# A change to a kernel

A Trainium2 kernel in raw Bass for eight cores. Each change is traced through the code before it is run; then its result is given, and at the end why.

## The kernel

This version passes the check below. Parts that the changes do not touch are left out, as marked.

~~~python
import math
from contextlib import ExitStack
import numpy as np
import concourse.bass as bass
from concourse import mybir
F32 = mybir.dt.float32
F32R = mybir.dt.float32r
BF16 = mybir.dt.bfloat16
I32 = mybir.dt.int32
ALU = mybir.AluOpType
ACT = mybir.ActivationFunctionType
AX = mybir.AxisListType
P = 128
CORES = 8
GROUP = 512
SLOTS = 80
SLOT_BASE = 1024.0
BLK = 32
NB = P // BLK
EPS = 1e-5
HALF = 0.5
OPC_ADD, ALU_LO, OP_START, NIB_A = 25, 16, 10, 0
IN_OP = OP_START + OPC_ADD
X_OP = 80 + OPC_ADD
FIELDS, NIB = 4, 16
RESULT = 100
OUT_LO, RES_END = 128, 192
DELTA = 2 * NIB + 1
NFEAT = 9
PIPE_ROWS = 2 * NFEAT
KF = 64
MAGIC = 1.5 * 2.0 ** 23
C_IDENT, C_TRI, C_NTRI, C_SLOT, C_NIBW, C_HOT, C_VAR, C_ROW, C_END = np.cumsum(
    [0, P, P, P, SLOTS, FIELDS * NIB, NIB, 8, 1]).tolist()
F_MAIN, F_MAIN_REM, F_REM_MAIN, F_REM, F_W3, F_B3, F_END = np.cumsum([0, 2 * P, 2 * BLK, 2 * P, P, 3 * BLK, 1]).tolist()
def position_table(seq_len, d_model):
    position = np.arange(seq_len, dtype=np.float32)[:, None]
    div_term = np.exp(np.arange(0, d_model, 2, dtype=np.float32) * (-math.log(10000.0) / d_model))
    pe = np.zeros((seq_len, d_model), dtype=np.float32)
    pe[:, 0::2] = np.sin(position * div_term)
    pe[:, 1::2] = np.cos(position * div_term)
    return pe
def constants(pe, batch):
    k = np.zeros((P, C_END), np.float32)
    i = np.arange(P)
    k[:, C_IDENT:C_TRI] = np.eye(P)
    k[:, C_TRI:C_NTRI] = i[:, None] <= i[None, :]
    k[:, C_NTRI:C_SLOT] = -(i[:, None] >= i[None, :]).astype(np.float32)
    k[:, C_SLOT:C_NIBW] = SLOT_BASE + np.arange(SLOTS)
    k[:, C_NIBW:C_HOT] = np.tile(NIB - np.arange(NIB), FIELDS)
    k[:, C_HOT:C_VAR] = np.arange(NIB)
    wide = pe.astype(np.float64)
    k[:, C_VAR:C_ROW] = wide.var(axis=1).reshape(8, P).T
    k[:, C_ROW] = i < batch
    return k
def after(eng, sem, count):
    if count > 0:
        eng.wait_ge(sem, count)
def vit_layer(nc, x_rep, x_nat, bw, lam, consts, peT_in, pe, wc, cls, ffn, wf, out):
    BATCH, D = out.shape[0], out.shape[2]
    TOK = out.shape[1] - 1
    NS = P
    F = x_nat.shape[1]
    GT = GROUP
    TPG = GT // P
    TILES = TOK // P
    G = BATCH * TOK // GT
    HALVES = TILES // TPG
    DC = D // P
    RG = NS + BLK
    WARM, WARM_MORE = 7, 3
    assert D == 512 and F <= BLK - 1 and TILES == 2 * TPG
    def tiles(g):
        return TPG + 1 if g == 1 else TPG
    def tile0(g):
        return TPG * ((g - 1) // BATCH)
    def h_index(g, c):
        return c if g == 1 else 1 + TPG * (g - 1) + c
# ... lines 79 to 82 left out
    PASSES = G + len(more)
    STORES = G + 3
    ctx = ExitStack()
    with ctx:
        def sb(name, shape, dt=F32):
            return ctx.enter_context(nc.sbuf_tensor(name, shape, dt))
        def sem(name):
            return ctx.enter_context(nc.semaphore(name))
        BW = sb("BW", [P, DC, RG])
        W4T = sb("W4T", [P, DC, NB, BLK])
        lam_sb = sb("lam_sb", [P, 2 + NS + TILES])
        t_col = lam_sb[:, 2 + NS:]
        log_decay = sb("log_decay", [P, 2 + NS])
        k_sb = sb("k_sb", [P, C_END])
        ident, tri = k_sb[:, C_IDENT:C_TRI], k_sb[:, C_TRI:C_NTRI]
        slot_no, hot = k_sb[:, C_SLOT:C_NIBW], k_sb[:, C_HOT:C_VAR]
        nib_w = k_sb[:, C_NIBW:C_HOT]
        var_pe = k_sb[:, C_VAR:C_ROW]
        row_mask = k_sb[:, C_ROW:C_END]
        ntri_bf = sb("ntri_bf", [P, P], BF16)
        ones_bf = sb("ones_bf", [P, P], BF16)
        mean_ones = sb("mean_ones", [P, P])
        ones5 = sb("ones5", [P, TPG + 1])
# ... lines 106 to 108 left out
        pe_u = sb("pe_u", [P, TILES, RG])
        wc_sb = sb("wc_sb", [P, 2 * D])
        W4, CT = wc_sb[:, 0:D], wc_sb[:, D:2 * D]
        w_x = sb("w_x", [P, D], F32R)
        w_mean = sb("w_mean", [P, BLK])
        r_x = sb("r_x", [P, RG], F32R)
        t_row = sb("t_row", [P, TOK])
        decayT = sb("decayT", [P, TOK])
        inv_decay = sb("inv_decay", [P, TILES, NS])
        cls_sb = sb("cls_sb", [P, D + DC])
        cls_st, cls_mv, cls_ve, cls_sd = (sb(n, [P, w]) for n, w in (("cls_st", 6), ("cls_mv", 2), ("cls_ve", 1), ("cls_sd", 1)))
        root_of_one = sb("root_of_one", [P, 1])
        cls_r = sb("cls_r", [P, 4])
        clsT = sb("clsT", [P, DC])
        carry_cls = sb("carry_cls", [P, 1])
# ... lines 124 to 134 left out
        xT = sb("xT", [P, G, GT], F32R)
        x_in = sb("x_in", [P, G, TPG, F])
        q_prod = sb("q_prod", [P, TPG, F])
        q_sum, ve1, sd1 = sb("q_sum", [P, TPG]), sb("ve1", [P, TPG]), sb("sd1", [P, TPG])
        rs1 = sb("rs1", [P, 4, TPG])
        state_in = sb("state_in", [P, 2, TPG, NS])
        carry = sb("carry", [P, G, TPG])
        stateT = sb("stateT", [P, 2, GT])
        ALL = 1 + TPG * G
        h1 = sb("h1", [P, ALL, D])
        o_sb = sb("o_sb", [P, ALL, D])
        h_sum, h_neg, h_sq = (sb(n, [P, ALL]) for n in ("h_sum", "h_neg", "h_sq"))
        ve2, sd2, thr = (sb(n, [P, TPG + 1]) for n in ("ve2", "sd2", "thr"))
# ... lines 148 to 152 left out
        marks, both = sb("marks", [P, TPG + 1, 3]), sb("both", [P, TPG + 1, 2])
# ... lines 154 to 173 left out
        bank = [ctx.enter_context(nc.psum_tensor(f"bank{n}", [P, 512], F32)) for n in range(8)]
        ps_scan = bank[2]
# ... lines 176 to 181 left out
        ld_peT = [sem(f"ld_peT{n}") for n in range(TILES // 2)]
        ld_pe = [sem(f"ld_pe{n}") for n in range(TILES // 2)]
        ld_xr = [sem(f"ld_xr{n}") for n in range(3)]
        ld_xn = [sem(f"ld_xn{n}") for n in range(3)]
        ones_ready, w_mean_ready, w_mean_sum, w_centred, r_ready, r_part, r_split = (
            sem(n) for n in ("ones_ready", "w_mean_ready", "w_mean_sum", "w_centred", "r_ready", "r_part", "r_split"))
        lam_exp, ld_step, clip_done, decay_exp, inv_ready, t_ready = (
            sem(n) for n in ("lam_exp", "ld_step", "clip_done", "decay_exp", "inv_ready", "t_ready"))
        cls_step, cls_root, clsT_ready, cls_state, cls_ready = (
            sem(n) for n in ("cls_step", "cls_root", "clsT_ready", "cls_state", "cls_ready"))
        pe_proj, pe_copied = sem("pe_proj"), sem("pe_copied")
        w_hi, w_split, wf_hi, wf_split, rows_zeroed, bf_ready = (
            sem(n) for n in ("w_hi", "w_split", "wf_hi", "wf_split", "rows_zeroed", "bf_ready"))
        first_hi, first_split, x_hi, x_split, u_ready, w_doubled = (
            sem(n) for n in ("first_hi", "first_split", "x_hi", "x_split", "u_ready", "w_doubled"))
        var_summed, var_shifted, ve1_ready, sd1_ready = (sem(n) for n in ("var_summed", "var_shifted", "ve1_ready", "sd1_ready"))
        root1 = [sem(f"root1_{n}") for n in range(4)]
        state_scaled, scan_ready, carry_ready, stateT_ready = (
            sem(n) for n in ("state_scaled", "scan_ready", "carry_ready", "stateT_ready"))
        h_ready, h_added, h_centre, h_squared, ve2_ready, sd2_ready, scale_done, o_scaled = (
            sem(n) for n in ("h_ready", "h_added", "h_centre", "h_squared", "ve2_ready", "sd2_ready", "scale_done", "o_scaled"))
        root2 = [sem(f"root2_{n}") for n in range(4)]
        thr_step, thr_ready, marks_done, row_masked, both_done, masks_done, active_done, sum_done = (
            sem(n) for n in ("thr_step", "thr_ready", "marks_done", "row_masked", "both_done", "masks_done", "active_done", "sum_done"))
        hits_done, max_done, nib_done, op_step, op_done, op_hi, op_split, feat_done, rows_ready = (
# ... lines 207 to 218 left out
        def u_tile(c):
            return bank[0][:, c * RG:(c + 1) * RG] if c < TPG - 1 else bank[1][:, 0:RG]
        def ps_pe(k):
            return bank[(3 if k < TPG else 5) + k % 2][:, 0:RG]
        def own(g):
            return slice(h_index(g, 0), h_index(g, 0) + tiles(g))
        def rows_of(g):
            first = 1 + P * tile0(g)
            return out[(g - 1) % BATCH, first:first + GT, :].rearrange("(c p) d -> p c d", p=P)
        @block.sync
        def _(sp):
            def load_x(part, groups):
                a, b = groups
                sp.dma_start(xr[:, a:b, :], x_rep[:, a * GT:b * GT].rearrange("p (g n) -> p g n", n=GT)
                             ).then_inc(ld_xr[part], 16)
                sp.dma_start(x_in[:, a:b, :, :],
                             x_nat[a * GT:b * GT, :].rearrange("(g c p) f -> p g c f", p=P, c=TPG)).then_inc(ld_xn[part], 16)
            def load_peT(n):
                sp.dma_start(peT[:, 2 * n:2 * n + 2, :, :], peT_in[:, 2 * n:2 * n + 2, :, :]).then_inc(ld_peT[n], 16)
            def load_pe(n):
                sp.dma_start(pe_sb[:, 2 * n:2 * n + 2, :],
                             pe[2 * P * n:2 * P * (n + 1), :].rearrange("(c p) d -> p c d", p=P)).then_inc(ld_pe[n], 16)
            sp.dma_start(lam_sb[:, :], lam).then_inc(ld_lam, 16)
            sp.dma_start(BW[:, :, :], bw).then_inc(ld_bw, 16)
            load_peT(0)
            sp.dma_start(xr[:, 0, :], x_rep[:, 0:GT]).then_inc(ld_xr[0], 16)
            load_peT(1)
            sp.dma_start(k_sb[:, :], consts).then_inc(ld_k, 16)
            sp.dma_start(x_in[:, 0, :, :], x_nat[0:GT, :].rearrange("(c p) f -> p c f", p=P)).then_inc(ld_xn[0], 16)
            sp.dma_start(cls_sb[:, :], cls).then_inc(ld_cls, 16)
            sp.dma_start(wc_sb[:, :], wc).then_inc(ld_wc, 16)
            load_pe(0)
            load_x(1, (1, 2))
            load_peT(2)
            load_pe(1)
            sp.dma_start(wf_sb[:, :, :], wf).then_inc(ld_wf, 16)
            load_peT(3)
            sp.dma_start(ffn_sb[:, :], ffn).then_inc(ld_ffn, 16)
            load_pe(2)
            load_pe(3)
            load_x(2, (2, G))
            for g in range(1, G):
                sp.wait_ge(o_done, g)
                sp.dma_start(rows_of(g), o_sb[:, h_index(g, 0):h_index(g, TPG), :]).then_inc(o_stored, 16)
                if g == 1:
                    sp.dma_start(out[:, 0, :], o_sb[0:BATCH, TPG, :]).then_inc(o_stored, 16)
            sp.wait_ge(o_scaled, G)
            mine = slice(h_index(G, 0), h_index(G, TPG))
            for cols in (slice(0, OUT_LO), slice(RES_END, D)):
                sp.dma_start(rows_of(G)[:, :, cols], o_sb[:, mine, cols]).then_inc(o_stored, 16)
            sp.wait_ge(o_done, G)
            sp.dma_start(rows_of(G)[:, :, OUT_LO:RES_END], o_sb[:, mine, OUT_LO:RES_END]).then_inc(o_stored, 16)
            sp.wait_ge(o_stored, 16 * STORES)
            sp.wait_ge(over_ready, 1)
            again = sp.value_load(over_flag[0:1, 0:1], min_val=0, max_val=1)
            with sp.If(again > 0):
                sp.wait_ge(o_done, PASSES)
                for g in range(1, G + 1):
                    sp.dma_start(rows_of(g)[:, :, OUT_LO:RES_END],
                                 o_sb[:, h_index(g, 0):h_index(g, TPG), OUT_LO:RES_END]).then_inc(o_restored, 16)
                sp.dma_start(out[:, 0, :], o_sb[0:BATCH, TPG, :]).then_inc(o_restored, 16)
                sp.wait_ge(o_restored, 16 * (G + 1))
            sp.nop()
        @block.gpsimd
        def _(pool):
            g_ = nc.gpsimd
            g_.iota(t_row[:, :], pattern=[[1, TOK]], base=1, channel_multiplier=0,
                    allow_small_or_imprecise_dtypes=True).then_inc(t_ready, 1)
            g_.memset(ones_bf[:, :], 1.0)
            pool.wait_ge(ld_bw, 16)
            g_.tensor_copy(BW2[:, :, 0:NS], BW[:, :, 0:NS])
            g_.tensor_scalar(BW2[:, :, NS:RG], BW[:, :, NS:RG], 2.0, None, ALU.mult).then_inc(w_doubled, 1)
            g_.memset(feat_rows[:, :, :].bitcast(F32), 0.0).then_inc(rows_zeroed, 1)
            pool.wait_ge(rows_zeroed, 1)
            def split_x(g):
                pool.wait_ge(ld_xr[min(g - 1, 2)], 16)
                g_.tensor_scalar(xT[:, g - 1, :], xr[:, g - 1, :], 1.0, None, ALU.mult).then_inc(x_hi, 1)
                pool.wait_ge(x_hi, g - 1)
                g_.tensor_tensor(xT[64:P, g - 1, :], xr[64:P, g - 1, :], xT[64:P, g - 1, :].bitcast(F32), ALU.subtract
                                 ).then_inc(x_split, 1)
                pool.wait_ge(x_split, g - 1)
            split_x(2)
            pool.wait_ge(ld_k, 16)
            g_.tensor_copy(ntri_bf[:, :], k_sb[:, C_NTRI:C_SLOT]).then_inc(bf_ready, 1)
            pool.wait_ge(bf_ready, 1)
            pool.wait_ge(wf_hi, 1)
            r = slice(BLK, KF)
            g_.tensor_tensor(w_feat[r, :, :], wf_sb[r, :, :], w_feat[r, :, :].bitcast(F32), ALU.subtract).then_inc(wf_split, 1)
            pool.wait_ge(wf_split, 1)
            for g in range(1, G + 1):
                if g + 2 <= G:
                    split_x(g + 2)
                nt, T, mine = tiles(g), slice(0, tiles(g)), own(g)
                pool.wait_ge(root2[3], g)
                g_.tensor_scalar(out_scale[:, mine], rs2[:, 3, T], 1.0, None, ALU.add)
                g_.tensor_tensor(out_bias[:, mine], h_neg[:, mine], rs2[:, 3, T], ALU.mult).then_inc(scale_done, 1)
                g_.tensor_tensor(op_c[:, T, :], h1[:, mine, X_OP:X_OP + 2], h_neg[:, mine].unsqueeze(2).to_broadcast([P, nt, 2]), ALU.add
                                 ).then_inc(op_step, 1)
                pool.wait_ge(op_step, g)
                g_.tensor_tensor(op_y[:, T, :], op_c[:, T, :], rs2[:, 3, T].unsqueeze(2).to_broadcast([P, nt, 2]), ALU.mult
                                 ).then_inc(op_done, 1)
                pool.wait_ge(op_done, g)
                after(pool, rows_ready, g - 1)
                g_.tensor_copy(feat[:, T, 4:8:2], op_y[:, T, :]).then_inc(op_hi, 1)
                pool.wait_ge(op_hi, g)
                g_.tensor_tensor(feat[:, T, 5:8:2], op_y[:, T, :], feat[:, T, 4:8:2].bitcast(F32), ALU.subtract).then_inc(op_split, 1)
                if g < G:
                    pool.wait_ge(slot_done, g)
                    after(pool, gather_ready, g - 2)
                    after(pool, selT_ready, g - 2)
                    for c in range(nt):
                        ins = g_.tensor_scalar(sel[:, g % 2, c, :], slot_no, slot_of[:, h_index(g, c):h_index(g, c) + 1], None, ALU.is_equal)
                    ins.then_inc(sel_ready, 1)
        @block.scalar
        def _(act):
            a = nc.scalar
            act.wait_ge(ld_lam, 16)
            a.activation(lam_sb[:, 0:2 + NS], lam_sb[:, 0:2 + NS], ACT.Exp).then_inc(lam_exp, 1)
            for n in range(HALVES):
                mine = slice(TPG * n, TPG * (n + 1))
                act.wait_ge(clip_done, 2 * n + 1)
                a.activation(inv_decay[:, mine, :], inv_decay[:, mine, :], ACT.Exp, scale=-1.0).then_inc(decay_exp, 1)
                act.wait_ge(clip_done, 2 * n + 2)
                a.activation(decayT[:, GT * n:GT * (n + 1)], decayT[:, GT * n:GT * (n + 1)], ACT.Exp).then_inc(decay_exp, 1)
                if n == 0:
                    act.wait_ge(ld_xr[0], 16)
                    a.copy(xT[:, 0, :], xr[:, 0, :]).then_inc(first_hi, 1)
            def copy_pe(k):
                act.wait_ge(pe_proj, k + 1)
                a.copy(pe_u[:, k, :], ps_pe(k)).then_inc(pe_copied, 1)
            def sqrt1(g):
                act.wait_ge(ve1_ready, g)
                a.activation(sd1[:, :], ve1[:, :], ACT.Sqrt).then_inc(sd1_ready, 1)
            def sqrt2(g):
                act.wait_ge(ve2_ready, g)
                a.activation(sd2[:, 0:tiles(g)], ve2[:, 0:tiles(g)], ACT.Sqrt).then_inc(sd2_ready, 1)
            def square(g, c):
                i = h_index(g, c)
                act.wait_ge(h_added, i + 1)
                a.activation(o_sb[:, i, :], h1[:, i, :], ACT.Square, bias=h_sum[:, i:i + 1], scale=-float(D), accum_out=h_sq[:, i:i + 1]
                             ).then_inc(h_squared, 1)
# ... lines 360 to 374 left out
            def hidden1(n):
                act.wait_ge(l1_ready, n)
                a.activation(hid1[:, 0:4, :], ps_hid, ACT.Relu).then_inc(relu1, 1)
                act.wait_ge(l1_rem_ready, n)
                a.activation(hid1[:, 4, :], ps_c[:, 0:SLOTS], ACT.Relu).then_inc(relu1_rem, 1)
            def copy_selT(n):
                act.wait_ge(selT_ready, n)
                after(act, spread_ready, n - 1)
                a.copy(selT[:, 0:TPG, :], ps_sel[0:SLOTS, :].rearrange("p (c t) -> p c t", t=P)).then_inc(selT_copied, 1)
            def hidden2(n):
                act.wait_ge(l2_ready, n)
                after(act, y3_parts, n - 1)
                a.activation(hid2[:, :, :], ps_hid[:, 0:3, :], ACT.Relu).then_inc(relu2, 1)
            def bias_y3(n):
                act.wait_ge(ld_ffn, 16)
                act.wait_ge(y3_parts, n)
                after(act, y3_ready, n - 1)
                a.activation(y3[:, :], ps_c[0:3 * BLK, 0:SLOTS], ACT.Identity, bias=b3).then_inc(y3_biased, 1)
# ... lines 393 to 460 left out
        def _(dve):
            v = nc.vector
            v.memset(mean_ones[:, :], 1.0 / D).then_inc(ones_ready, 1)
            v.memset(ones5[:, :], 1.0)
            v.memset(feat[:, :, NFEAT - 1:NFEAT].bitcast(F32), 1.0)
            dve.wait_ge(lam_exp, 1)
            v.tensor_scalar(log_decay[:, :], lam_sb[:, 0:2 + NS], lam_sb[:, 1:2], -1.0, ALU.mult, ALU.mult).then_inc(ld_step, 1)
            dve.wait_ge(ld_step, 1)
            v.tensor_scalar(log_decay[:, :], log_decay[:, :], 0.0, None, ALU.min).then_inc(ld_step, 1)
            def clip(n):
                for c in range(TPG * n, TPG * (n + 1)):
                    ins = v.tensor_scalar(inv_decay[:, c, :], log_decay[:, 2:2 + NS], t_col[:, c:c + 1], -30.0, ALU.mult, ALU.max)
                ins.then_inc(clip_done, 1)
            def clip_turned(n):
                cols = slice(GT * n, GT * (n + 1))
                v.tensor_scalar(decayT[:, cols], t_row[:, cols], log_decay[:, 0:1], -30.0, ALU.mult, ALU.max
                                ).then_inc(clip_done, 1)
            dve.wait_ge(ld_step, 2)
            clip(0)
            dve.wait_ge(w_mean_ready, 1)
            v.reduce_sum(w_mean[:, :], bank[6][:, 0:DC * BLK].rearrange("p (c f) -> p f c", c=DC), axis=AX.X).then_inc(w_mean_sum, 1)
            dve.wait_ge(w_mean_sum, 1)
            v.tensor_tensor(W4T[:, :, :, :], BW[:, :, NS:RG].unsqueeze(2).to_broadcast([P, DC, NB, BLK]),
                            w_mean[:, :].unsqueeze(1).unsqueeze(1).to_broadcast([P, DC, NB, BLK]), ALU.subtract
                            ).then_inc(w_centred, 1)
            dve.wait_ge(t_ready, 1)
            clip_turned(0)
            clip(1)
            clip_turned(1)
            dve.wait_ge(first_hi, 1)
            v.tensor_tensor(xT[64:P, 0, :], xr[64:P, 0, :], xT[64:P, 0, :].bitcast(F32), ALU.subtract).then_inc(first_split, 1)
            dve.wait_ge(decay_exp, 1)
            v.tensor_scalar(inv_decay[:, 0:TPG, :], inv_decay[:, 0:TPG, :], 1e6, None, ALU.min).then_inc(inv_ready, 1)
            dve.wait_ge(r_ready, 1)
            v.tensor_copy(r_x[:, :], bank[5][:, 0:RG]).then_inc(r_part, 1)
            dve.wait_ge(r_part, 1)
            for r in (slice(BLK, 2 * BLK), slice(3 * BLK, P)):
                v.tensor_tensor(r_x[r, :], bank[5][r, 0:RG], r_x[r, :].bitcast(F32), ALU.subtract).then_inc(r_split, 1)
            dve.wait_ge(decay_exp, 3)
            v.tensor_scalar(inv_decay[:, TPG:TILES, :], inv_decay[:, TPG:TILES, :], 1e6, None, ALU.min).then_inc(inv_ready, 1)
            def cls_mean():
                dve.wait_ge(ld_cls, 16)
                v.bn_stats(cls_st[:, :], cls_sb[:, 0:D]).then_inc(cls_step, 1)
                dve.wait_ge(cls_step, 1)
                v.bn_aggr(cls_mv[:, :], cls_st[:, :]).then_inc(cls_step, 1)
                dve.wait_ge(cls_step, 2)
                v.tensor_scalar(clsT[:, :], cls_sb[:, D:D + DC], cls_mv[:, 0:1], None, ALU.subtract).then_inc(clsT_ready, 1)
                v.tensor_scalar(cls_ve[:, :], cls_mv[:, 1:2], EPS, None, ALU.add).then_inc(cls_step, 1)
            def cls_norm(k):
                if k == 0:
                    dve.wait_ge(cls_root, 1)
                    v.reciprocal(cls_r[:, 0:1], cls_sd[:, :]).then_inc(cls_step, 1)
                elif k == 1:
                    dve.wait_ge(cls_step, 4)
                    v.tensor_tensor(cls_r[:, 1:2], cls_r[:, 0:1], cls_r[:, 0:1], ALU.mult).then_inc(cls_step, 1)
                elif k == 2:
                    dve.wait_ge(cls_step, 5)
                    v.scalar_tensor_tensor(cls_r[:, 2:3], cls_r[:, 1:2], -0.5, cls_ve[:, :], ALU.mult, ALU.mult).then_inc(cls_step, 1)
                else:
                    dve.wait_ge(cls_step, 6)
                    v.scalar_tensor_tensor(cls_r[:, 3:4], cls_r[:, 2:3], 1.5, cls_r[:, 0:1], ALU.add, ALU.mult).then_inc(cls_step, 1)
            def cls_carry():
                dve.wait_ge(cls_step, 7)
                dve.wait_ge(cls_state, 1)
                v.tensor_tensor(carry_cls[:, :], bank[7][:, 0:1], cls_r[:, 3:4], ALU.mult).then_inc(cls_step, 1)
                dve.wait_ge(cls_step, 8)
                v.tensor_copy(stateT_cls[:, :], carry_cls[:, 0:1].to_broadcast([P, P])).then_inc(cls_ready, 1)
            def u_var(g):
                dve.wait_ge(u_ready, g)
                dve.wait_ge(ld_xn[min(g - 1, 2)], 16)
                for c in range(TPG):
                    ins = v.scalar_tensor_tensor(q_prod[:, c, :], u_tile(c)[:, NS:NS + F], 1.0 / D, x_in[:, g - 1, c, :],
                                                 ALU.mult, ALU.mult, accum_out=q_sum[:, c:c + 1])
                ins.then_inc(var_summed, 1)
            def u_var_pe(g):
                t0 = tile0(g)
                dve.wait_ge(var_summed, g)
                v.tensor_tensor(ve1[:, :], q_sum[:, :], var_pe[:, t0:t0 + TPG], ALU.add).then_inc(var_shifted, 1)
            def u_var_eps(g):
                dve.wait_ge(var_shifted, g)
                v.tensor_scalar(ve1[:, :], ve1[:, :], 0.0, EPS, ALU.max, ALU.add).then_inc(ve1_ready, 1)
            def newton(k, sems, n, t, sd, ve, nt):
                if k:
# ... lines 544 to 553 left out
            def newton1(k, g):
                if k == 0:
                    dve.wait_ge(sd1_ready, g)
                newton(k, root1, g, rs1, sd1[:, :], ve1[:, :], TPG)
            def newton2(k, g):
                nt = tiles(g)
                if k == 0:
                    dve.wait_ge(sd2_ready, g)
                    after(dve, op_done, g - 1)
                newton(k, root2, g, rs2, sd2[:, 0:nt], ve2[:, 0:nt], nt)
            def u_scale(g, c):
                if c == 0:
                    dve.wait_ge(root1[3], g)
                    after(dve, scan_ready, TPG * (g - 2))
                ins = v.scalar_tensor_tensor(state_in[:, g % 2, c, :], u_tile(c)[:, 0:NS], rs1[:, 3, c:c + 1],
                                             inv_decay[:, tile0(g) + c, :], ALU.mult, ALU.mult)
                ins.then_inc(state_scaled, 1)
            def carry_on(g):
                dve.wait_ge(scan_ready, TPG * g)
                if tile0(g):
                    dve.wait_ge(carry_ready, g - BATCH)
                v.tensor_tensor_scan(carry[:, g - 1, :], ones5[:, 0:TPG], ps_scan[:, P - 1:GT:P], before(g, 0), ALU.mult, ALU.add
                                     ).then_inc(carry_ready, 1)
            def before(g, c):
                if c:
                    return carry[:, g - 1, c - 1:c]
                return carry[:, g - 1 - BATCH, TPG - 1:TPG] if tile0(g) else carry_cls[:, 0:1]
            def turn_state(g, c):
                if c == 0:
                    after(dve, h_ready, h_index(g - 2, tiles(g - 2)) if g > 2 else 0)
                dve.wait_ge(scan_ready, TPG * g)
                if c or tile0(g):
                    dve.wait_ge(carry_ready, g if c else g - BATCH)
                first = (tile0(g) + c) * P
                v.scalar_tensor_tensor(stateT[:, g % 2, c * P:(c + 1) * P], ps_scan[:, c * P:(c + 1) * P], before(g, c),
                                       decayT[:, first:first + P], ALU.add, ALU.mult).then_inc(stateT_ready, 1)
            def h_add(g, c):
                i = h_index(g, c)
                dve.wait_ge(h_ready, i + 1)
                base = pe_sb[:, tile0(g) + c, :] if c < TPG else cls_sb[:, 0:D]
                if c < TPG:
                    dve.wait_ge(ld_pe[(tile0(g) + c) // 2], 16)
                v.scalar_tensor_tensor(h1[:, i, :], ps_h[i % 2][:, :], 1.0, base, ALU.mult, ALU.add,
                                       accum_out=h_sum[:, i:i + 1]).then_inc(h_added, 1)
            def h_eps(g):
                dve.wait_ge(h_squared, h_index(g, tiles(g) - 1) + 1)
                v.tensor_scalar(ve2[:, 0:tiles(g)], h_sq[:, own(g)], 1.0 / D ** 3, EPS, ALU.mult, ALU.add).then_inc(ve2_ready, 1)
                v.tensor_scalar(h_neg[:, own(g)], h_sum[:, own(g)], -1.0 / D, None, ALU.mult).then_inc(h_centre, 1)
            def h_norm(g):
                T, mine = slice(0, tiles(g)), own(g)
                dve.wait_ge(root2[3], g)
                dve.wait_ge(h_centre, g)
                v.scalar_tensor_tensor(thr[:, T], ve2[:, T], HALF, rs2[:, 3, T], ALU.mult, ALU.mult).then_inc(thr_step, 1)
                dve.wait_ge(thr_step, g)
                v.tensor_tensor(thr[:, T], thr[:, T], h_neg[:, mine], ALU.subtract).then_inc(thr_ready, 1)
            def mark_active(g):
                nt, T, mine = tiles(g), slice(0, tiles(g)), own(g)
                dve.wait_ge(thr_ready, g)
                v.tensor_tensor(marks[:, T, :], h1[:, mine, 0:3], thr[:, T].unsqueeze(2).to_broadcast([P, nt, 3]), ALU.is_gt
                                ).then_inc(marks_done, 1)
                for c in range(nt):
                    ins = v.scalar_tensor_tensor(first_hit[:, c, :], h1[:, h_index(g, c), ALU_LO:ALU_LO + FIELDS * NIB],
                                                 thr[:, c:c + 1], nib_w, ALU.is_gt, ALU.mult)
                    if c == 0:
                        dve.wait_ge(marks_done, g)
                        if nt > TPG:
                            v.tensor_tensor(marks[:, TPG, :], marks[:, TPG, :], row_mask.to_broadcast([P, 3]), ALU.mult
                                            ).then_inc(row_masked, 1)
                            dve.wait_ge(row_masked, 1)
                        v.tensor_tensor(both[:, T, :], marks[:, T, 1:3], marks[:, T, 0:1].to_broadcast([P, nt, 2]), ALU.mult
                                        ).then_inc(both_done, 1)
                    elif c == 1:
                        dve.wait_ge(both_done, g)
                        v.tensor_copy(masks[:, mine, 0], both[:, T, 0])
                        v.tensor_tensor(masks[:, mine, 1], both[:, T, 1], both[:, T, 0], ALU.is_gt).then_inc(masks_done, 1)
                    elif c == 2:
                        dve.wait_ge(masks_done, g)
                        after(dve, slots_ready, g - 1)
                        v.tensor_tensor(active[:, T], masks[:, mine, 0].bitcast(F32), masks[:, mine, 1].bitcast(F32), ALU.add
                                        ).then_inc(active_done, 1)
                ins.then_inc(hits_done, 1)
                dve.wait_ge(active_done, g)
                v.tensor_tensor_scan(active_sum[:, T], ones5[:, T], active[:, T], 0.0, ALU.mult, ALU.add).then_inc(sum_done, 1)
            def features(g, k):
                nt, T, mine = tiles(g), slice(0, tiles(g)), own(g)
                if k == 0:
                    dve.wait_ge(hits_done, g)
                    v.reduce_max(hit_max[:, T, :], first_hit[:, T, :].rearrange("p c (f k) -> p c f k", f=FIELDS), axis=AX.X
                                 ).then_inc(max_done, 1)
                elif k == 1:
                    dve.wait_ge(max_done, g)
                    v.tensor_scalar(hit_pos[:, T, :], hit_max[:, T, :], -1.0, float(NIB), ALU.mult, ALU.add).then_inc(nib_done, 1)
                elif k == 2:
                    dve.wait_ge(nib_done, g)
                    v.scalar_tensor_tensor(feat[:, T, 0:4], hit_max[:, T, :], 0.0, hit_pos[:, T, :], ALU.is_gt, ALU.mult
                                           ).then_inc(feat_done, 1)
                else:
                    dve.wait_ge(feat_done, g)
                    dve.wait_ge(op_split, g)
                    dve.wait_ge(rows_zeroed, 1)
                    for m in range(2):
                        ins = v.tensor_tensor(
                            feat_rows[:, mine, 0:KF].rearrange("p c (d f) -> p c d f", d=2)[:, :, :, NFEAT * m:NFEAT * (m + 1)],
                            feat[:, T, :].bitcast(F32).unsqueeze(2).to_broadcast([P, nt, 2, NFEAT]),
                            masks[:, mine, m:m + 1].bitcast(F32).unsqueeze(3).to_broadcast([P, nt, 2, NFEAT]), ALU.mult)
                    ins.then_inc(rows_ready, 1)
            def number_slots(g):
                nt, T = tiles(g), slice(0, tiles(g))
                dve.wait_ge(slots_ready, g)
                v.scalar_tensor_tensor(slot_of[:, own(g)], active[:, T], SLOT_BASE, ps_sel[:, 0:nt], ALU.mult, ALU.add
                                       ).then_inc(slot_done, 1)
                v.tensor_scalar(over[:, g - 1:g], ps_sel[:, 8:9], float(SLOTS), None, ALU.is_gt).then_inc(over_step, 1)
            def select(n, c, slots, nt):
                if c == 0:
# ... lines 668 to 673 left out
            def result(n, k):
# ... lines 675 to 683 left out
                elif k == 2:
                    dve.wait_ge(res_done, n)
                    v.tensor_scalar(res_up[:, :], res[:, 0:2], 0.0, MAGIC, ALU.max, ALU.add).then_inc(res_rounded, 1)
                elif k == 3:
                    dve.wait_ge(res_rounded, n)
                    v.tensor_scalar(res_int[:, :], res_up[:, :], -MAGIC, float(NIB - 1), ALU.add, ALU.min).then_inc(res_back, 1)
                    after(dve, spread_ready, n - 1)
                    v.tensor_scalar(delta[:, 2 * NIB:DELTA], res[:, 2:3], HALF, HALF, ALU.is_gt, ALU.mult)
                else:
                    dve.wait_ge(res_back, n)
                    v.tensor_tensor(delta[:, 0:2 * NIB].rearrange("p (o k) -> p o k", o=2),
                                    hot[0:SLOTS, :].unsqueeze(1).to_broadcast([SLOTS, 2, NIB]),
                                    res_int[:, :].unsqueeze(2).to_broadcast([SLOTS, 2, NIB]), ALU.is_equal).then_inc(delta_ready, 1)
            def add_result(n, g):
                nt = tiles(g)
                dve.wait_ge(spread_ready, n)
                dve.wait_ge(o_scaled, g)
                cols = o_sb[:, own(g), OUT_LO:OUT_LO + DELTA]
                v.scalar_tensor_tensor(cols, ps_c[:, 0:nt * DELTA].rearrange("p (c k) -> p c k", k=DELTA), 2.0, cols,
                                       ALU.mult, ALU.add).then_inc(o_done, 1)
            cls_mean()
            dve.wait_ge(ld_wc, 16)
# ... lines 706 to 710 left out
            u_var(1)
            u_var_pe(1)
            u_var_eps(1)
            for k in range(4):
                newton1(k, 1)
                cls_norm(k)
            dve.wait_ge(inv_ready, 1)
            u_scale(1, 0)
            cls_carry()
            for c in range(1, TPG):
                u_scale(1, c)
            dve.wait_ge(decay_exp, 4)
            dve.wait_ge(inv_ready, 2)
            turn_state(1, 0)
            carry_on(1)
            for c in range(1, TPG):
                turn_state(1, c)
            h_add(1, 0)
            h_add(1, 1)
            u_var(2)
            u_var_pe(2)
            u_var_eps(2)
            for s in range(G + 1):
                g, e = s + 1, s + 2
                if s == 0:
# ... lines 736 to 740 left out
                    newton1(3, e)
                    u_scale(e, 0)
                    u_scale(e, 1)
                    u_scale(e, 2)
                    u_scale(e, 3)
                    h_add(g, TPG)
                    carry_on(e)
                    turn_state(e, 0)
                    turn_state(e, 1)
                    turn_state(e, 2)
                    h_eps(g)
                    turn_state(e, 3)
                    newton2(0, g)
                    newton2(1, g)
                    newton2(2, g)
                    newton2(3, g)
                    h_norm(g)
                    mark_active(g)
# ... lines 759 to 768 left out
                elif s < G - 1:
# ... lines 770 to 773 left out
                    newton1(3, e)
                    u_scale(e, 0)
                    u_scale(e, 1)
                    u_scale(e, 2)
                    u_scale(e, 3)
                    h_add(g, 3)
                    carry_on(e)
                    turn_state(e, 0)
                    turn_state(e, 1)
                    h_eps(g)
                    turn_state(e, 2)
                    newton2(0, g)
                    newton2(1, g)
                    newton2(2, g)
                    newton2(3, g)
                    h_norm(g)
                    turn_state(e, 3)
                    mark_active(g)
                    h_add(e, 0)
                    features(g, 0)
                    if e < G:
                        u_var(e + 1)
                    result(s, 0)
# ... lines 797 to 861 left out
        def _(pe_):
# ... lines 863 to 866 left out
            pe_.wait_ge(ld_bw, 16)
            t.matmul(bank[6][:, 0:DC * BLK], mean_ones[:, :], BW[:, :, NS:RG], start=True, stop=True).then_inc(w_mean_ready, 1)
            for _ in range(WARM_MORE):
                t.matmul(bank[7][:, 0:P], mean_ones[:, :], mean_ones[:, :], start=True, stop=True)
# ... lines 871 to 878 left out
            def embed(g, c):
                if c == 0:
# ... lines 881 to 884 left out
                    else:
                        pe_.wait_ge(x_split, g - 1)
                        pe_.wait_ge(state_scaled, TPG * (g - 1))
                pe_.wait_ge(pe_copied, tile0(g) + c + 1)
                t.matmul(u_tile(c), ident, pe_u[:, tile0(g) + c, :], start=True, stop=False)
                ins = t.matmul(u_tile(c), xT[:, g - 1, c * P:(c + 1) * P], r_x[:, :], start=False, stop=True)
                if c == TPG - 1:
                    ins.then_inc(u_ready, 1)
            def scan(g):
                after(pe_, stateT_ready, TPG * (g - 1))
                for c in range(TPG):
                    pe_.wait_ge(state_scaled, TPG * (g - 1) + c + 1)
                    t.matmul(ps_scan[:, c * P:(c + 1) * P], state_in[:, g % 2, c, :], tri, start=True, stop=True).then_inc(scan_ready, 1)
            def hidden(g, c):
                i = h_index(g, c)
                if c < TPG:
                    pe_.wait_ge(stateT_ready, TPG * (g - 1) + c + 1)
                after(pe_, h_added, i - 1)
                if c < TPG:
                    t.matmul(ps_h[i % 2][:, :], xT[:, g - 1, c * P:(c + 1) * P], w_x[:, :], start=True, stop=False)
                    t.matmul(ps_h[i % 2][:, :], stateT[:, g % 2, c * P:(c + 1) * P], CT, start=False, stop=True
                             ).then_inc(h_ready, 1)
                else:
                    pe_.wait_ge(cls_ready, 1)
                    t.matmul(ps_h[i % 2][:, :], stateT_cls[:, :], CT, start=True, stop=True).then_inc(h_ready, 1)
            def keep_busy(n):
                pe_.wait_ge(h_added, h_index(G, TPG) - 1)
                for _ in range(n):
                    t.matmul(ps_h[h_index(G, TPG) % 2][:, :], xT[:, G - 1, 0:P], w_x[:, :], start=True, stop=True)
            def count(g):
# ... lines 915 to 919 left out
                t.matmul(ps_sel[:, 0:nt], ones_bf[:, :], active_sum[:, 0:nt], start=False, stop=True)
                t.matmul(ps_sel[:, 8:9], ones_bf[:, :], active_sum[:, nt - 1:nt], start=True, stop=True).then_inc(slots_ready, 1)
            def gather(n, g):
                nt = tiles(g)
# ... lines 924 to 935 left out
            def turn_selection(n, g):
                after(pe_, selT_copied, n - 1)
                for c in range(TPG):
                    ins = t.transpose(ps_sel[0:SLOTS, c * P:(c + 1) * P], sel[:, n % 2, c, :].bitcast(F32), ident)
                ins.then_inc(selT_ready, 1)
# ... lines 941 to 964 left out
            def layer3(n):
                pe_.wait_ge(relu2, n)
                for k in range(3):
                    ins = t.matmul(ps_c[BLK * k:BLK * (k + 1), 0:SLOTS], w3[:, k, :], hid2[:, k, :], start=True, stop=True)
                ins.then_inc(y3_parts, 1)
            def turn_result(n):
                pe_.wait_ge(y3_biased, n)
                t.transpose(ps_c[0:SLOTS, 0:3 * BLK], y3[:, :], ident[0:3 * BLK, 0:3 * BLK]).then_inc(y3_ready, 1)
# ... lines 973 to 1103 left out
    for first, part in ((F_MAIN, main), (F_MAIN_REM, main_rem), (F_REM_MAIN, rem_main), (F_REM, rem), (F_W3, w3)):
        w[:, first:first + part[0].size] = part.reshape(P, -1)
    return w, wf.reshape(2 * BLK, 8, P)
def kernel(x, cls_tok, L0_tok_W, L0_attn_log_lambda, L0_attn_B, L0_attn_C, L0_attn_log_dt,
# ... lines 1108 to 1114 left out
    W, B, C = np.asarray(L0_tok_W), np.asarray(L0_attn_B), np.asarray(L0_attn_C)
    cls_row = np.asarray(cls_tok).reshape(-1)
    D, NS = W.shape[1], B.shape[0]
    DC = D // P
    def chunks(a):
        return a.T.reshape(DC, P, -1).transpose(1, 0, 2)
# ... lines 1121 to 1130 left out
    shared = {
# ... lines 1132 to 1136 left out
        "wc": np.concatenate([np.tile(W_pad, (NB, 1)), C.T], axis=1),
        "cls": np.concatenate([np.tile(cls_row[None, :], (P, 1)), cls_row.reshape(DC, P).T], axis=1),
# ... lines 1139 to 1143 left out
    for c in range(CORES):
# ... lines 1145 to 1148 left out
        maps.append(dict(x_rep=np.tile(x_pad, (NB, 1)), x_nat=x_nat, **shared))
    names = ("x_rep", "x_nat", "bw", "lam", "consts", "peT", "pe", "wc", "cls", "ffn", "wf")
    args = [nc.dram_tensor(f"in_{n}", maps[0][n].shape, F32, kind="ExternalInput").ap() for n in names]
    out = nc.dram_tensor("out", (share, tok + 1, D), F32, kind="ExternalOutput").ap()
# ... lines 1153 to 1156 left out
~~~

## The check

Each version is built for the chip and then run in the instruction-level simulator with its race detector on. The run must end, and the outputs must be finite and agree with the reference within bounds. A version can fail by a data race, a semaphore race, a deadlock, NaN or inf, wrong values, a read of memory that it has not written, or a refusal by the build. The simulator fills memory that was never written with NaN and refuses most reads of bytes that still belong to an earlier tile.

## Change 1, to the kernel above

~~~diff
--- before.py
+++ after.py
@@ -30,8 +30,8 @@
 PIPE_ROWS = 2 * NFEAT
 KF = 64
 MAGIC = 1.5 * 2.0 ** 23
-C_IDENT, C_TRI, C_NTRI, C_SLOT, C_NIBW, C_HOT, C_VAR, C_ROW, C_END = np.cumsum(
-    [0, P, P, P, SLOTS, FIELDS * NIB, NIB, 8, 1]).tolist()
+C_IDENT, C_NTRI, C_SLOT, C_NIBW, C_HOT, C_VAR, C_ROW, C_END = np.cumsum(
+    [0, P, P, SLOTS, FIELDS * NIB, NIB, 8, 1]).tolist()
 F_MAIN, F_MAIN_REM, F_REM_MAIN, F_REM, F_W3, F_B3, F_END = np.cumsum([0, 2 * P, 2 * BLK, 2 * P, P, 3 * BLK, 1]).tolist()
 def position_table(seq_len, d_model):
     position = np.arange(seq_len, dtype=np.float32)[:, None]
@@ -43,8 +43,7 @@
 def constants(pe, batch):
     k = np.zeros((P, C_END), np.float32)
     i = np.arange(P)
-    k[:, C_IDENT:C_TRI] = np.eye(P)
-    k[:, C_TRI:C_NTRI] = i[:, None] <= i[None, :]
+    k[:, C_IDENT:C_NTRI] = np.eye(P)
     k[:, C_NTRI:C_SLOT] = -(i[:, None] >= i[None, :]).astype(np.float32)
     k[:, C_SLOT:C_NIBW] = SLOT_BASE + np.arange(SLOTS)
     k[:, C_NIBW:C_HOT] = np.tile(NIB - np.arange(NIB), FIELDS)
@@ -94,7 +93,7 @@
         t_col = lam_sb[:, 2 + NS:]
         log_decay = sb("log_decay", [P, 2 + NS])
         k_sb = sb("k_sb", [P, C_END])
-        ident, tri = k_sb[:, C_IDENT:C_TRI], k_sb[:, C_TRI:C_NTRI]
+        ident = k_sb[:, C_IDENT:C_NTRI]
         slot_no, hot = k_sb[:, C_SLOT:C_NIBW], k_sb[:, C_HOT:C_VAR]
         nib_w = k_sb[:, C_NIBW:C_HOT]
         var_pe = k_sb[:, C_VAR:C_ROW]
@@ -112,9 +111,10 @@
         w_x = sb("w_x", [P, D], F32R)
         w_mean = sb("w_mean", [P, BLK])
         r_x = sb("r_x", [P, RG], F32R)
+        rate = sb("rate", [P, 1])
         t_row = sb("t_row", [P, TOK])
-        decayT = sb("decayT", [P, TOK])
-        inv_decay = sb("inv_decay", [P, TILES, NS])
+        ratio = sb("ratio", [P, TOK])
+        weight = sb("weight", [P, TILES, NS])
         cls_sb = sb("cls_sb", [P, D + DC])
         cls_st, cls_mv, cls_ve, cls_sd = (sb(n, [P, w]) for n, w in (("cls_st", 6), ("cls_mv", 2), ("cls_ve", 1), ("cls_sd", 1)))
         root_of_one = sb("root_of_one", [P, 1])
@@ -138,7 +138,6 @@
         q_sum, ve1, sd1 = sb("q_sum", [P, TPG]), sb("ve1", [P, TPG]), sb("sd1", [P, TPG])
         rs1 = sb("rs1", [P, 4, TPG])
         state_in = sb("state_in", [P, 2, TPG, NS])
-        carry = sb("carry", [P, G, TPG])
         stateT = sb("stateT", [P, 2, GT])
         ALL = 1 + TPG * G
         h1 = sb("h1", [P, ALL, D])
@@ -185,8 +184,8 @@
         ld_xn = [sem(f"ld_xn{n}") for n in range(3)]
         ones_ready, w_mean_ready, w_mean_sum, w_centred, r_ready, r_part, r_split = (
             sem(n) for n in ("ones_ready", "w_mean_ready", "w_mean_sum", "w_centred", "r_ready", "r_part", "r_split"))
-        lam_exp, ld_step, clip_done, decay_exp, inv_ready, t_ready = (
-            sem(n) for n in ("lam_exp", "ld_step", "clip_done", "decay_exp", "inv_ready", "t_ready"))
+        lam_exp, ld_step, clip_done, decay_exp, weight_ready, t_ready, room_left = (
+            sem(n) for n in ("lam_exp", "ld_step", "clip_done", "decay_exp", "weight_ready", "t_ready", "room_left"))
         cls_step, cls_root, clsT_ready, cls_state, cls_ready = (
             sem(n) for n in ("cls_step", "cls_root", "clsT_ready", "cls_state", "cls_ready"))
         pe_proj, pe_copied = sem("pe_proj"), sem("pe_copied")
@@ -196,8 +195,7 @@
             sem(n) for n in ("first_hi", "first_split", "x_hi", "x_split", "u_ready", "w_doubled"))
         var_summed, var_shifted, ve1_ready, sd1_ready = (sem(n) for n in ("var_summed", "var_shifted", "ve1_ready", "sd1_ready"))
         root1 = [sem(f"root1_{n}") for n in range(4)]
-        state_scaled, scan_ready, carry_ready, stateT_ready = (
-            sem(n) for n in ("state_scaled", "scan_ready", "carry_ready", "stateT_ready"))
+        state_scaled, state_turned, stateT_ready = (sem(n) for n in ("state_scaled", "state_turned", "stateT_ready"))
         h_ready, h_added, h_centre, h_squared, ve2_ready, sd2_ready, scale_done, o_scaled = (
             sem(n) for n in ("h_ready", "h_added", "h_centre", "h_squared", "ve2_ready", "sd2_ready", "scale_done", "o_scaled"))
         root2 = [sem(f"root2_{n}") for n in range(4)]
@@ -282,7 +280,7 @@
         @block.gpsimd
         def _(pool):
             g_ = nc.gpsimd
-            g_.iota(t_row[:, :], pattern=[[1, TOK]], base=1, channel_multiplier=0,
+            g_.iota(t_row[:, :], pattern=[[1, TOK]], base=0, channel_multiplier=0,
                     allow_small_or_imprecise_dtypes=True).then_inc(t_ready, 1)
             g_.memset(ones_bf[:, :], 1.0)
             pool.wait_ge(ld_bw, 16)
@@ -337,9 +335,9 @@
             for n in range(HALVES):
                 mine = slice(TPG * n, TPG * (n + 1))
                 act.wait_ge(clip_done, 2 * n + 1)
-                a.activation(inv_decay[:, mine, :], inv_decay[:, mine, :], ACT.Exp, scale=-1.0).then_inc(decay_exp, 1)
+                a.activation(weight[:, mine, :], weight[:, mine, :], ACT.Exp).then_inc(decay_exp, 1)
                 act.wait_ge(clip_done, 2 * n + 2)
-                a.activation(decayT[:, GT * n:GT * (n + 1)], decayT[:, GT * n:GT * (n + 1)], ACT.Exp).then_inc(decay_exp, 1)
+                a.activation(ratio[:, GT * n:GT * (n + 1)], ratio[:, GT * n:GT * (n + 1)], ACT.Exp, scale=-1.0).then_inc(decay_exp, 1)
                 if n == 0:
                     act.wait_ge(ld_xr[0], 16)
                     a.copy(xT[:, 0, :], xr[:, 0, :]).then_inc(first_hi, 1)
@@ -465,17 +463,19 @@
             v.memset(feat[:, :, NFEAT - 1:NFEAT].bitcast(F32), 1.0)
             dve.wait_ge(lam_exp, 1)
             v.tensor_scalar(log_decay[:, :], lam_sb[:, 0:2 + NS], lam_sb[:, 1:2], -1.0, ALU.mult, ALU.mult).then_inc(ld_step, 1)
-            dve.wait_ge(ld_step, 1)
+            v.tensor_scalar(rate[:, :], lam_sb[:, 0:1], lam_sb[:, 1:2], 0.0, ALU.mult, ALU.max).then_inc(ld_step, 1)
+            dve.wait_ge(ld_step, 2)
             v.tensor_scalar(log_decay[:, :], log_decay[:, :], 0.0, None, ALU.min).then_inc(ld_step, 1)
             def clip(n):
                 for c in range(TPG * n, TPG * (n + 1)):
-                    ins = v.tensor_scalar(inv_decay[:, c, :], log_decay[:, 2:2 + NS], t_col[:, c:c + 1], -30.0, ALU.mult, ALU.max)
+                    ins = v.tensor_scalar(weight[:, c, :], log_decay[:, 2:2 + NS], t_col[:, c:c + 1], -30.0, ALU.mult, ALU.max)
                 ins.then_inc(clip_done, 1)
             def clip_turned(n):
                 cols = slice(GT * n, GT * (n + 1))
-                v.tensor_scalar(decayT[:, cols], t_row[:, cols], log_decay[:, 0:1], -30.0, ALU.mult, ALU.max
-                                ).then_inc(clip_done, 1)
-            dve.wait_ge(ld_step, 2)
+                v.tensor_scalar(ratio[:, cols], t_row[:, cols], log_decay[:, 0:1], 30.0, ALU.mult, ALU.add).then_inc(room_left, 1)
+                dve.wait_ge(room_left, n + 1)
+                v.tensor_scalar(ratio[:, cols], ratio[:, cols], rate[:, 0:1], 0.0, ALU.min, ALU.max).then_inc(clip_done, 1)
+            dve.wait_ge(ld_step, 3)
             clip(0)
             dve.wait_ge(w_mean_ready, 1)
             v.reduce_sum(w_mean[:, :], bank[6][:, 0:DC * BLK].rearrange("p (c f) -> p f c", c=DC), axis=AX.X).then_inc(w_mean_sum, 1)
@@ -490,14 +490,14 @@
             dve.wait_ge(first_hi, 1)
             v.tensor_tensor(xT[64:P, 0, :], xr[64:P, 0, :], xT[64:P, 0, :].bitcast(F32), ALU.subtract).then_inc(first_split, 1)
             dve.wait_ge(decay_exp, 1)
-            v.tensor_scalar(inv_decay[:, 0:TPG, :], inv_decay[:, 0:TPG, :], 1e6, None, ALU.min).then_inc(inv_ready, 1)
+            v.tensor_scalar(weight[:, 0:TPG, :], weight[:, 0:TPG, :], 1e6, 1.0, ALU.mult, ALU.min).then_inc(weight_ready, 1)
             dve.wait_ge(r_ready, 1)
             v.tensor_copy(r_x[:, :], bank[5][:, 0:RG]).then_inc(r_part, 1)
             dve.wait_ge(r_part, 1)
             for r in (slice(BLK, 2 * BLK), slice(3 * BLK, P)):
                 v.tensor_tensor(r_x[r, :], bank[5][r, 0:RG], r_x[r, :].bitcast(F32), ALU.subtract).then_inc(r_split, 1)
             dve.wait_ge(decay_exp, 3)
-            v.tensor_scalar(inv_decay[:, TPG:TILES, :], inv_decay[:, TPG:TILES, :], 1e6, None, ALU.min).then_inc(inv_ready, 1)
+            v.tensor_scalar(weight[:, TPG:TILES, :], weight[:, TPG:TILES, :], 1e6, 1.0, ALU.mult, ALU.min).then_inc(weight_ready, 1)
             def cls_mean():
                 dve.wait_ge(ld_cls, 16)
                 v.bn_stats(cls_st[:, :], cls_sb[:, 0:D]).then_inc(cls_step, 1)
@@ -564,29 +564,26 @@
             def u_scale(g, c):
                 if c == 0:
                     dve.wait_ge(root1[3], g)
-                    after(dve, scan_ready, TPG * (g - 2))
+                    after(dve, state_turned, TPG * (g - 2))
                 ins = v.scalar_tensor_tensor(state_in[:, g % 2, c, :], u_tile(c)[:, 0:NS], rs1[:, 3, c:c + 1],
-                                             inv_decay[:, tile0(g) + c, :], ALU.mult, ALU.mult)
+                                             weight[:, tile0(g) + c, :], ALU.mult, ALU.mult)
                 ins.then_inc(state_scaled, 1)
-            def carry_on(g):
-                dve.wait_ge(scan_ready, TPG * g)
-                if tile0(g):
-                    dve.wait_ge(carry_ready, g - BATCH)
-                v.tensor_tensor_scan(carry[:, g - 1, :], ones5[:, 0:TPG], ps_scan[:, P - 1:GT:P], before(g, 0), ALU.mult, ALU.add
-                                     ).then_inc(carry_ready, 1)
-            def before(g, c):
-                if c:
-                    return carry[:, g - 1, c - 1:c]
-                return carry[:, g - 1 - BATCH, TPG - 1:TPG] if tile0(g) else carry_cls[:, 0:1]
-            def turn_state(g, c):
-                if c == 0:
+            def recur(g, part):
+                cols = slice(part * GT // 2, (part + 1) * GT // 2)
+                first = tile0(g) * P
+                dve.wait_ge(state_turned, TPG * (g - 1) + (part + 1) * TPG // 2)
+                if part:
+                    dve.wait_ge(stateT_ready, 2 * g - 1)
+                    start = stateT[:, g % 2, GT // 2 - 1:GT // 2]
+                elif tile0(g):
+                    dve.wait_ge(stateT_ready, 2 * (g - BATCH))
+                    start = stateT[:, g % 2, GT - 1:GT]
+                else:
+                    start = carry_cls[:, 0:1]
+                if part == 0:
                     after(dve, h_ready, h_index(g - 2, tiles(g - 2)) if g > 2 else 0)
-                dve.wait_ge(scan_ready, TPG * g)
-                if c or tile0(g):
-                    dve.wait_ge(carry_ready, g if c else g - BATCH)
-                first = (tile0(g) + c) * P
-                v.scalar_tensor_tensor(stateT[:, g % 2, c * P:(c + 1) * P], ps_scan[:, c * P:(c + 1) * P], before(g, c),
-                                       decayT[:, first:first + P], ALU.add, ALU.mult).then_inc(stateT_ready, 1)
+                v.tensor_tensor_scan(stateT[:, g % 2, cols], ratio[:, first + cols.start:first + cols.stop], ps_scan[:, cols],
+                                     start, ALU.mult, ALU.add).then_inc(stateT_ready, 1)
             def h_add(g, c):
                 i = h_index(g, c)
                 dve.wait_ge(h_ready, i + 1)
@@ -714,17 +711,16 @@
             for k in range(4):
                 newton1(k, 1)
                 cls_norm(k)
-            dve.wait_ge(inv_ready, 1)
+            dve.wait_ge(weight_ready, 1)
             u_scale(1, 0)
             cls_carry()
             for c in range(1, TPG):
                 u_scale(1, c)
             dve.wait_ge(decay_exp, 4)
-            dve.wait_ge(inv_ready, 2)
-            turn_state(1, 0)
-            carry_on(1)
-            for c in range(1, TPG):
-                turn_state(1, c)
+            dve.wait_ge(weight_ready, 2)
+            dve.wait_ge(cls_ready, 1)
+            recur(1, 0)
+            recur(1, 1)
             h_add(1, 0)
             h_add(1, 1)
             u_var(2)
@@ -744,12 +740,9 @@
                     u_scale(e, 2)
                     u_scale(e, 3)
                     h_add(g, TPG)
-                    carry_on(e)
-                    turn_state(e, 0)
-                    turn_state(e, 1)
-                    turn_state(e, 2)
+                    recur(e, 0)
                     h_eps(g)
-                    turn_state(e, 3)
+                    recur(e, 1)
                     newton2(0, g)
                     newton2(1, g)
                     newton2(2, g)
@@ -777,17 +770,14 @@
                     u_scale(e, 2)
                     u_scale(e, 3)
                     h_add(g, 3)
-                    carry_on(e)
-                    turn_state(e, 0)
-                    turn_state(e, 1)
+                    recur(e, 0)
                     h_eps(g)
-                    turn_state(e, 2)
                     newton2(0, g)
                     newton2(1, g)
                     newton2(2, g)
                     newton2(3, g)
+                    recur(e, 1)
                     h_norm(g)
-                    turn_state(e, 3)
                     mark_active(g)
                     h_add(e, 0)
                     features(g, 0)
@@ -891,14 +881,14 @@
                 if c == TPG - 1:
                     ins.then_inc(u_ready, 1)
             def scan(g):
-                after(pe_, stateT_ready, TPG * (g - 1))
+                after(pe_, stateT_ready, 2 * (g - 1))
                 for c in range(TPG):
                     pe_.wait_ge(state_scaled, TPG * (g - 1) + c + 1)
-                    t.matmul(ps_scan[:, c * P:(c + 1) * P], state_in[:, g % 2, c, :], tri, start=True, stop=True).then_inc(scan_ready, 1)
+                    t.transpose(ps_scan[:, c * P:(c + 1) * P], state_in[:, g % 2, c, :], ident).then_inc(state_turned, 1)
             def hidden(g, c):
                 i = h_index(g, c)
                 if c < TPG:
-                    pe_.wait_ge(stateT_ready, TPG * (g - 1) + c + 1)
+                    pe_.wait_ge(stateT_ready, 2 * (g - 1) + 2 * c // TPG + 1)
                 after(pe_, h_added, i - 1)
                 if c < TPG:
                     t.matmul(ps_h[i % 2][:, :], xT[:, g - 1, c * P:(c + 1) * P], w_x[:, :], start=True, stop=False)
~~~

### Trace

1. The diff, hunk by hunk.
 - Constants: the `C_TRI` block (128 columns) goes. `ident` becomes `k_sb[:, C_IDENT:C_NTRI]`; `tri` goes.
 - Buffers: `rate` [P,1] is new, `decayT` becomes `ratio`, `inv_decay` becomes `weight`, `carry` goes.
 - Semaphores: `weight_ready`, `room_left` and `state_turned` come in; `inv_ready`, `scan_ready` and `carry_ready` go.
 - Pool: the `t_row` iota starts at 0.
 - ScalarE: `weight` gets Exp, `ratio` gets Exp with scale -1.
 - VectorE: `rate`, a two-step `clip_turned`, new clamps on `weight`. `recur(g, part)` replaces `carry_on` and `turn_state`.
 - TensorE: `scan` transposes `state_in` into `ps_scan` (bank 2). `hidden` waits on new `stateT_ready` counts.

2. Constants. With `[0, P, P, SLOTS, ...]` the cumulative names give C_IDENT 0, C_NTRI 128, C_SLOT 256. Eight names meet eight values. `constants` fills 0:128 with the identity and 128:256 with the negative triangle; `ntri_bf` reads `C_NTRI:C_SLOT`. `k_sb` takes its width from `C_END`, as the array does. SBUF shrinks: `tri` frees 512 bytes, `carry` a few more, and `rate` adds little.

3. Is the algebra the same? Before, the state was d_t·(carry + Σ min(1/d, 1e6)·u), with d_t = exp(max(t·ld, -30)). The recurrence needs weight d·min(1/d, 1e6) = min(1, 1e6·d). The code has Exp of the clipped product, then `1e6, 1.0, ALU.mult, ALU.min`: equal. The ratio d_t/d_{t-1} is exp(-rate) while neither is clipped, exp(-(30+(t-1)·ld)) at the crossing, and 1 afterwards. With `t_row` holding t-1, the code forms 30+(t-1)·ld, then the minimum with `rate`, then the maximum with 0, then exp of its negative. All three cases agree. At column 0 the room is 30, so the ratio is the first decay applied to `carry_cls`, as before. All values lie in finite ranges.

4. Setup counts. `ld_step` rises at `log_decay` and at `rate`; the wait for 2 needs both, and the clip makes 3 before `dve.wait_ge(ld_step, 3)`. So `rate` is complete before `clip_turned` reads it. `room_left` reaches 1 and 2 for n = 0 and 1, each awaited before the second instruction. `clip_done` still rises in the order clip(0), turned(0), clip(1), turned(1), which matches ScalarE's waits 1, 2, 3, 4. `decay_exp` 1 and 3 gate the weight clamps, and 4 gates the last half of `ratio`. `weight_ready` 1 and 2 follow.

5. Does the scan start from the right column? G = BATCH·TOK/512 with TOK = 1024, so G = 2·BATCH. BATCH itself is set by lines not printed. With BATCH = 2, which the two-slot design and the buffer sizes suggest, group 3 reads `stateT[:, 1, 511]`, left by group 1, and group 4 reads slot 0 from group 2. No other group writes those slots in between. `stateT_ready` must reach 2·(3-2) = 2 for group 3, which is group 1 complete. Part 1 starts from column 255 after 2g-1, so part 0 is complete before part 1 can overwrite column 511. A larger even BATCH would meet an overwritten slot; that cannot be decided here.

6. Can the `stateT` overwrite pass `hidden`? For g = 3, part 0 waits for `h_ready` 5, which is h_index(1, 5); for g = 4 it waits for 9. These cover every matmul of group g-2. On the reading side, `hidden(1, c)` waits for 1, 1, 2, 2 and `hidden(4, c)` for 7, 7, 8, 8, matching the halves. Closed.

7. Can `state_in` be overwritten early? `u_scale(3, 0)` waits for `state_turned` 4, that is all transposes of group 1. Each transpose waits for its own `state_scaled`. Its output is fp32 [128,128] in one bank; both operands are SBUF fp32. The scan has only one PSUM tensor, `ps_scan`, beside `ratio` in SBUF, so VectorE's limit of one PSUM tensor input holds.

8. Does `recur` share bank 2 with a running transpose? The removed `turn_state` and `carry_on` both had `dve.wait_ge(scan_ready, TPG * g)`: all four writes were done before any read. The new line is `dve.wait_ge(state_turned, TPG * (g - 1) + (part + 1) * TPG // 2)`. For g = 1 this gives 2 for part 0 and 4 for part 1. Part 0 reads columns 0:256 of `ps_scan`. Transposes c = 2 and 3 write columns 256:512 of the same 2 KiB bank, over all 128 partitions.

9. Does another wait cover c = 2 and 3? VectorE's order for group 1 is `u_scale(1,0)`, `cls_carry`, `u_scale(1,1..3)`, then waits for `decay_exp` 4, `weight_ready` 2 and `cls_ready` 1, then `recur(1,0)`. `cls_ready` is raised inside `cls_carry`, before `u_scale(1,3)`; the other two come from setup. None depends on transposes 2 or 3. Transpose 3 can start only after `u_scale(1,3)` raises `state_scaled` to 4, and `recur(1,0)` is the next VectorE work. PE guards transpose 3 only by `stateT_ready` 0 and `state_scaled` 4, so neither waits for the other.

10. Do disjoint columns excuse it? The Trainium skill's PSUM page says that two engines on one bank and quadrant at once collide, reads included, even at disjoint columns, and that the hardware neither arbitrates nor stalls. All four quadrants are touched by both. The overlap is likely in time as well: the transpose follows the last `u_scale` by a semaphore hop, while the scan streams 256 columns.

11. Later groups. For e = 2, `u_scale(2,3)` comes before `h_add(1, TPG)` and `recur(2,0)`. That `h_add` waits for `h_ready` 5, and whether PE issues `hidden(1,4)` after `scan(2)` is in lines left out. This could close some later groups but not group 1. Part 1 waits for 4g and is clean; `scan(g+1)` waits for `stateT_ready` 2g, so its writes follow both reads.

12. Weighing. Values, counts and names hold, with BATCH the one unseen number. No wait cycle appears. The fault is the half-count wait: `recur(1,0)` reading bank 2 is unordered against the transposes of tiles 2 and 3 into that bank, in the first group and before any output is stored. A PSUM bank conflict between VectorE and TensorE is forecast as the first failure.

Verdict before the run: it fails with a data race (chance of passing: 17 in 100).

### Result

The version failed with a data race.

~~~text
PsumBankConflict: PSUM bank conflict (core 0): DVE READ(bank2) and the earlier PE WRITE(bank2) both use PSUM bank 2, partitions 0-31, and nothing orders them: the earlier instruction is PE instruction #54 and engine DVE is only synchronized with PE instructions through #53.
Prior Instruction I-2062 :  PE Matmult wait:S[state_scaled]>=3 out=[dt.float32@bank2_set+256:[[512, 128], [1, 128]]] in=[dt.float32@k_sb_set:[[425, 128], [1, 128]], dt.float32@state_in_set+768:[[1024, 128], [1, 128]]] start_tensor_calc=True stop_tensor_calc=True is_transpose=True tile_size=(128, 128) tile_position=(0, 0)  update:S[state_turned]++1
Current Instruction I-949 : DVE TensorScalarPtr wait:S[state_turned]>=2 out=[dt.float32@stateT_set+512:[[1024, 128], [1, 256]]] in=[dt.float32@ratio_set:[[1024, 128], [1, 256]], dt.float32@carry_cls_set:[[1, 128], [1, 1]], dt.float32@bank2_set:[[512, 128], [1, 256]]] op0=AluOpType.mult reverse0=False op1=AluOpType.add reverse1=False apply_transpose=False is_tensor_scalar_addr=False is_scalar_tensor_tensor=True is_tensor_tensor_scan=True negate_second_output=False  update:S[stateT_ready]++1
~~~

## Trying a fix

Step 8 found this fault: PE #54 is transpose c = 2 of group 1, awaiting `state_scaled` 3, while `recur(1, 0)` waits only for `state_turned` 2, through #53. Part 0 must await all four writes of bank 2, `TPG * g`; part 1 already does.

~~~diff
--- before.py
+++ after.py
@@ -572,5 +572,5 @@
                 cols = slice(part * GT // 2, (part + 1) * GT // 2)
                 first = tile0(g) * P
-                dve.wait_ge(state_turned, TPG * (g - 1) + (part + 1) * TPG // 2)
+                dve.wait_ge(state_turned, TPG * g)
                 if part:
                     dve.wait_ge(stateT_ready, 2 * g - 1)
~~~

Both parts now start after all four transposes of their group, and `scan(g + 1)` still waits for `stateT_ready` 2g, so no PE write of bank 2 can meet either read. All four `u_scale` calls precede `recur(1, 0)`, and the removed `carry_on` waited for the same count, so no wait cycle is expected. The remaining risks are a hidden fault in left-out lines, rounding gathered over the long recurrence, and the unseen BATCH; they weigh less than the cure. Chance of passing: 86 in 100.

The patched version passed the check.

The run confirms that the full count closes the bank conflict, and the check found no second fault behind it; the patched version was not run on a chip. The patch cures the fault and gives up only the overlap of part 0 with transposes 2 and 3. The split scan stays, and part 1's wait is unchanged in value. No other printed line shows the slip. The forecast's "no PE write of bank 2" rests partly on left-out lines.

## Why change 1 failed

The rule comes from the message and from the Trainium skill's PSUM page: two engines on one bank and 32-partition quadrant at once collide, even at disjoint columns, and the read data can be wrong. Before the change, `dve.wait_ge(scan_ready, TPG * g)` held every read of the bank behind all four writes. A chip run whose accesses overlap would be harmed; not run.

The trace in hindsight. The forecast was right. Steps 8 to 10 decided it, and they hold. The message names tile 2; step 9 argued mainly from tile 3, but its finding covered both. Step 5 took BATCH = 2 as a guess, and step 11 rested on left-out PE order. The failing run settles the bank conflict in group 1. The patched version's pass supports, in the simulator and within the check's bounds, the algebra of step 3 and the start columns of step 5, since the patch changes only that wait.

To carry over. When a change lets VectorE start on part of a PSUM bank after a partial count of TensorE writes, check that every write to that bank and quadrant is ordered against the read, not only the writes to the columns read.
